# A change to a kernel

A Trainium2 kernel in Tile. Each change is traced through the code before it is run; then its result is given, and at the end why.

## The inputs

From the reference program:

~~~python
kernel_name = 'mk_cond_resid_d4_seqx_r2_8cd747'
~~~

The reference program's inputs, by name, type and shape:

~~~text
x: float32 [8, 512, 512]
cond_1024: float32 [8, 512]
mask_Bx1x1xS_ff0: float32 [8, 1, 1, 512]
L0_cond_w_W: float32 [1024, 1024]
L0_cond_w_b: float32 [1024]
L0_cond_wx_W: float32 [512, 512]
L0_cond_wx_b: float32 [512]
L0_cond_wh_W: float32 [512, 512]
L0_cond_wh_b: float32 [512]
L1_cond_Wx: float32 [512, 512]
L1_cond_Wh: float32 [512, 512]
L1_cond_b: float32 [512]
L2_cond_Wx: float32 [512, 512]
L2_cond_Wh: float32 [512, 512]
L2_cond_b: float32 [512]
L3_cond_c_attn_w: float32 [512, 1536]
L3_cond_c_attn_b: float32 [1536]
L3_cond_c_proj_w: float32 [512, 512]
L3_cond_c_proj_b: float32 [512]
L3_cond_uk_w: float32 [512, 512]
L3_cond_uk_b: float32 [512]
L3_cond_uv_w: float32 [512, 512]
L3_cond_uv_b: float32 [512]
~~~

## The kernel

This version passes the check below. Parts that the changes do not touch are left out, as marked.

~~~python
import math
from contextlib import ExitStack
import concourse.bass as bass
import concourse.tile as tile
from concourse import mybir
from concourse.masks import make_identity
from concourse._compat import with_exitstack
F32 = mybir.dt.float32
BF16 = mybir.dt.bfloat16
AF = mybir.ActivationFunctionType
ALU = mybir.AluOpType
AX = mybir.AxisListType
PSUM = bass.MemoryType.PSUM
P = 128
D = 512
KC = D // P
BP = 32
G = 4
OFF = (0, 2 * G + 1, 5 * G + 1)
AHEAD = G + 1
NS = 5
# ... lines 22 to 27 stand in the diff
def cond_residual_kernel(
    ctx: ExitStack,
    tc: tile.TileContext,
    x_blocks: bass.AP,
    cond: bass.AP,
    cond_t: bass.AP,
    mask: bass.AP,
    mask_t: bass.AP,
    w_w: bass.AP,
    w_b: bass.AP,
# ... lines 38 to 56 left out
):
    nc = tc.nc
    NB, _, _, B, TB = x_blocks.shape
    T = NB * TB
    NQ = T // P
    assert B * TB == P
    const = ctx.enter_context(tc.tile_pool(name="const", bufs=1))
    big = ctx.enter_context(tc.tile_pool(name="big", bufs=1))
    ident = const.tile([P, P], F32, name="ident")
    make_identity(nc, ident)
    ct = const.tile([P, KC, B], F32, name="ct")
    for j in range(KC):
# ... lines 69 to 75 stand in the diff
        wpool = rec.enter_context(tc.tile_pool(name="wrec", bufs=1))
# ... lines 77 to 90 stand in the diff
        def split(parts, w, r, sub):
            nc.scalar.copy(parts[:, 0, :], upper(w))
            sub.tensor_tensor(r, w, parts[:, 0, :], ALU.subtract)
            nc.scalar.copy(parts[:, 1, :], upper(r))
# ... lines 95 to 100 stand in the diff
            for j in range(KC):
                nc.sync.dma_start(
                    x[j * BP : (j + 1) * BP],
                    x_blocks[n].rearrange("(c a) j b t -> j a c b t", c=KC)[j],
                )
            xb[n] = xpool.tile([P, KC, TB, B], F32, tag="xb", name=f"xb{n}")
            nc.scalar.copy(xb[n].rearrange("p c t b -> p c b t"), x)
        load_x(0)
        for c in range(KC):
# ... lines 110 to 116 stand in the diff
            split(v0[:, c], w[:, 0 : 2 * D], r[:, 0 : 2 * D], nc.vector)
            split(v0o[:, c], w[:, 2 * D :], r[:, 2 * D :], nc.vector)
        load_x(1)
# ... lines 120 to 126 stand in the diff
        bias12 = wpool.tile([P, 2, KC], F32, name="bias12")
        bh = wpool.tile([P, KC], F32, name="bh")
        def load_bias(to, ap):
            for j in range(KC):
                nc.scalar.dma_start(
                    to[j * BP : (j + 1) * BP, :],
                    ap[j * P : (j + 1) * P].rearrange("(c a) -> a c", c=KC),
                )
        load_bias(bias0[:, 0:KC], w_b[0:D])
        load_bias(bias0[:, KC : 2 * KC], w_b[D:])
        load_bias(bias0[:, 2 * KC :], wx_b)
        load_bias(bh, wh_b)
        for l, ap in enumerate((b1, b2)):
            for u in range(2):
                q = 2 * l + u
                for v in range(2):
                    j = 2 * v + u
                    nc.scalar.dma_start(
                        bias12[q * BP : (q + 1) * BP, v, :],
                        ap[j * P : (j + 1) * P].rearrange("(c a) -> a c", c=KC),
                    )
        s0, s12 = [], []
        for i in range(2):
            s0.append(wpool.tile([P, 3 * KC, B, NS], F32, name=f"s0_{i}"))
            s12.append(wpool.tile([P, 2 * KC, B, NS], F32, name=f"s12_{i}"))
# ... lines 152 to 162 stand in the diff
            h12.append(wpool.tile([P, 2, KC, B, 4], F32, name=f"h12_{i}"))
            nc.vector.memset(h0[i], 0.0)
            nc.vector.memset(h12[i], 0.0)
        def part(h, i):
            return h[..., i]
        def top(h, i):
            return h.bitcast(BF16)[..., 2 * i + 1]
# ... lines 170 to 181 stand in the diff
            for l in range(2):
                nc.vector.tensor_copy(part(h12[i][:, l], 0), ct)
            for l in range(2):
                rest(nc.vector, h12[i][:, l])
        pg, raw = {}, {}
        def chunk_of(l, s):
            at = s - OFF[l] + AHEAD
            return at - at % G, at % G
        def tokens(t, c):
            return xb[t // TB][:, c, t % TB : t % TB + G, :].rearrange("p t b -> p (t b)")
# ... lines 192 to 215 left out
        def given(s, first):
# ... lines 217 to 219 left out
            i, n, ps = (0, 3, slice(0, P)) if first else (1, 2, rows_of(layers))
            to = gpool.tile([P, n * KC, G * B], F32, tag=f"raw{i}", name=f"raw{i}_{s}")
            raw[i, s] = to
            nc.vector.transpose(to[ps].rearrange("p c r -> p (c r)"), pg[i][ps])
        def place(s, layers):
# ... lines 225 to 227 left out
            if layers[0] == 0:
# ... lines 229 to 231 left out
                ):
                    bias = bias0[:, k].unsqueeze(2).to_broadcast([P, k.stop - k.start, B])
                    nc.gpsimd.tensor_tensor(to, share[:, k], bias, ALU.add)
            else:
                ps = rows_of(layers)
                bias = bias12[ps].rearrange("p v c -> p (v c)").unsqueeze(2)
# ... lines 238 to 252 left out
        def stream12(out, h, layers):
            for c in range(KC):
                for i in range(3):
                    for l in layers:
                        w = v12[:, l - 1, c, i].rearrange("p (v u n) -> p u v n", v=2, u=2)
                        for u in range(2):
                            q = 2 * (l - 1) + u
                            nc.tensor.matmul(
                                out[q * BP : (q + 1) * BP, :].rearrange("r (v n) -> r v n", v=2),
# ... lines 262 to 265 left out
        def turned(to, p):
            nc.vector.transpose(
                to[:, :, :, 0 : NS - 1], p.rearrange("p (k b i) -> p k b i", b=B, i=NS - 1)
            )
        def summed(to, parts):
# ... lines 271 to 276 stand in the diff
            later = [l for l in now if l]
            old0, new0 = h0[s % 2], h0[(s + 1) % 2]
            old12, new12 = h12[s % 2], h12[(s + 1) % 2]
            if 0 in now:
                ph = pst.tile([P, 2 * P], F32, tag="ph", name=f"ph_{s}")
                po = pst.tile([P, P], F32, tag="po", name=f"po_{s}")
                stream(ph, old0, v0, 2)
                stream(po, old0, v0o, 1)
            if 0 in given_to:
                give0(s)
            give12(s, [l for l in given_to if l])
# ... lines 288 to 293 stand in the diff
                    return sp.tile([P, n, B], F32, tag=name, name=f"{name}_{s}")
                def scan(to, q, ab):
                    to, q, ab = (x.rearrange("p c b i -> p (c b i)") for x in (to, q, ab))
# ... lines 297 to 318 stand in the diff
                place(s + 1, [l for l in nxt if l])
# ... lines 320 to 325 stand in the diff
                s_ = sp.tile([P, 2 * KC, B], F32, tag="s_", name=f"s_{s}")
                summed(s_[ps], s12[s % 2][ps])
                for l in later:
                    fr = rows_of([l])
                    for v in range(2):
                        nc.scalar.activation(
                            part(new12[v * 2 * BP : (v + 1) * 2 * BP, l - 1], 0),
                            s_[fr, v * KC : (v + 1) * KC],
                            AF.Tanh,
                        )
                rest(nc.gpsimd, new12 if len(later) == 2 else new12[:, later[0] - 1])
# ... lines 337 to 346 stand in the diff
            for s in range(-AHEAD, T + OFF[2]):
                n, at = divmod(s + AHEAD + 2 * G, TB)
# ... lines 349 to 468 stand in the diff
        nc.gpsimd.tensor_scalar(parts, upper(mb), nth[:, 0:1], None, ALU.mult)
        nc.gpsimd.tensor_tensor(r2, r1, upper(r1), ALU.subtract)
        nc.gpsimd.tensor_scalar(r1, upper(r1), nth[:, 1:2], None, ALU.mult)
# ... lines 472 to 479 stand in the diff
        nc.vector.memset(wt, 0.0)
        to = tails[b % 2]
        for m in range(NQ - 1):
            n = (m + 1) * P
            top = a2.tile([P, 2], F32, tag="top", name=f"top_{b}_{m}")
# ... lines 485 to 492 stand in the diff
            nc.gpsimd.tensor_copy(
                to[:, m + 1 :, (m + 1) * HG : (m + 2) * HG],
                ec[:, m + 1 :].unsqueeze(2).to_broadcast([P, NQ - 1 - m, HG]),
            )
        mk[b] = parts, masked, ntail, wt
    def values(b):
        p = wtile(f"pl_{b}")
# ... lines 500 to 506 stand in the diff
            return ap.rearrange("p (c i a) -> p c i a", c=KC, i=HG)
# ... lines 508 to 542 stand in the diff
                out.rearrange("(j c a) b t -> j c a b t", j=KC, c=KC)[j, c, :, b, :],
                res[j * BP : (j + 1) * BP, :],
            )
    def open_scores(g):
        b, c = divmod(g, KC)
# ... lines 548 to 554 stand in the diff
        p = p[:, 0 : NQ * HG].rearrange("p (m i) -> p m i", m=NQ)
        nc.vector.tensor_copy(simg, p)
        nleast = a2.tile([P, NQ, HG], F32, tag="nleast", name=f"nleast_{g}")
        ntail = mk[b][2].unsqueeze(2).to_broadcast([P, NQ, HG])
        nc.vector.scalar_tensor_tensor(nleast, simg, -1.0, ntail, ALU.mult, ALU.min)
        ntop = a2.tile([P, NQ, HG], F32, tag="ntop", name=f"ntop_{g}")
        den = a2.tile([P, NQ, HG], F32, tag="den", name=f"den_{g}")
        st[g] = simg, nleast, ntop, den
    def scores(g, m):
        b, c = divmod(g, KC)
        parts, masked = mk[b][0:2]
        _, nleast, ntop, den = st[g]
        n, qs = (m + 1) * P, slice(m * P, (m + 1) * P)
        pairs = []
        for h in range(0, HG, 2):
# ... lines 570 to 576 stand in the diff
            pairs.append((h, s))
        for h, s in pairs:
            nc.vector.copy_predicated(
                s[:, :, m * P : n], unseen.unsqueeze(1).to_broadcast([P, 2, P]),
                masked[:, qs].unsqueeze(1).to_broadcast([P, 2, P]),
            )
            top = a3.tile([P, 2], F32, tag="rtop", name=f"rtop_{g}_{m}_{h}")
            nc.vector.tensor_reduce(top, s[:, :, 0:n], AX.X, ALU.max)
            nc.vector.scalar_tensor_tensor(
                ntop[:, m, h : h + 2], top, -1.0, nleast[:, m, h : h + 2], ALU.mult, ALU.min
# ... lines 587 to 593 stand in the diff
        b = g // KC
        simg, _, ntop, den = st[g]
        two = a2.tile([P, 2, NQ, HG], F32, tag="two", name=f"two_{g}")
        nc.gpsimd.tensor_tensor(two[:, 0], simg, ntop, ALU.add)
        ntail = mk[b][2].unsqueeze(2).to_broadcast([P, NQ, HG])
        nc.gpsimd.tensor_tensor(two[:, 1], ntop, ntail, ALU.subtract)
        st["two", g] = two
    def shares_exp(g):
        two = st["two", g]
        nc.scalar.activation(two, two, AF.Exp)
        den, wt = st[g][3], mk[g // KC][3].unsqueeze(2).to_broadcast([P, NQ, HG])
        more = a2.tile([P, NQ, HG], F32, tag="more", name=f"more_{g}")
        nc.gpsimd.tensor_tensor(more, two[:, 1], wt, ALU.mult)
        nc.gpsimd.tensor_tensor(den, den, two[:, 0], ALU.add)
        nc.gpsimd.tensor_tensor(den, den, more, ALU.add)
    def divide(g):
        den, two = st[g][3], st["two", g]
# ... lines 611 to 621 stand in the diff
                x[:, m, (m + 1) * HG : (m + 2) * HG], two[:, 1, m], den[:, m], ALU.mult
# ... lines 623 to 633 stand in the diff
            for i in range(HG):
# ... lines 635 to 715 stand in the diff
    ("Wx1", "L1_cond_Wx"), ("Wh1", "L1_cond_Wh"), ("b1", "L1_cond_b"),
    ("Wx2", "L2_cond_Wx"), ("Wh2", "L2_cond_Wh"), ("b2", "L2_cond_b"),
    ("attn_w", "L3_cond_c_attn_w"), ("attn_b", "L3_cond_c_attn_b"),
    ("proj_w", "L3_cond_c_proj_w"), ("proj_b", "L3_cond_c_proj_b"),
    ("uk_wT", "L3_cond_uk_w"), ("uk_b", "L3_cond_uk_b"),
    ("uv_wT", "L3_cond_uv_w"), ("uv_b", "L3_cond_uv_b"),
]
def kernel(**inputs):
# ... lines 724 to 731 left out
    B, T, _ = x.shape
    TB = P // B
# ... lines 734 to 746 left out
    for name, a in laid.items():
        a = _np.ascontiguousarray(a)
        arrays[f"in_{name}_dram"] = a
        args.append(
            nc.dram_tensor(
# ... lines 752 to 754 left out
    args.append(nc.dram_tensor("out_dram", (D, B, T), F32, kind="ExternalOutput").ap())
# ... lines 756 to 759 left out
~~~

## The check

Each version is built for the chip and then run in the instruction-level simulator with its race detector on. The run must end, and the outputs must be finite and agree with the reference within bounds. A version can fail by a data race, a semaphore race, a deadlock, NaN or inf, wrong values, a read of memory that it has not written, or a refusal by the build. The simulator fills memory that was never written with NaN and refuses most reads of bytes that still belong to an earlier tile. Tile gives a tile its slot at its first write; tiles of one tag take their slots in the order in which the code first writes them, while other ready work may be reordered; a deadlock over slots is found when the kernel is built.

## Change 1, to the kernel above

~~~diff
--- before.py
+++ after.py
@@ -22,6 +22,7 @@
 HEADS = 16
 HD = D // HEADS
 HG = P // HD
+BLOCKS = [64] * 7 + [32, 16, 16]
 MASK_OUT = -10000.0
 LOWEST = -3.0e38
 @with_exitstack
@@ -69,7 +70,104 @@
         nc.sync.dma_start(
             ct[j * BP : (j + 1) * BP], cond_t.rearrange("(c a) j b -> j a c b", c=KC)[j]
         )
-    x3 = const.tile([P, KC, B, T], F32, name="x3")
+    dram = ctx.enter_context(tc.tile_pool(name="dram", bufs=1, space=bass.MemoryType.DRAM))
+    x_out = dram.tile([KC, P, B, T], F32, name="x_out")
+    qk_out = dram.tile([2, KC, P, B, T], F32, name="qk_out")
+    v_out = dram.tile([B, T, D], F32, name="v_out")
+    qscale = 1.0 / math.sqrt(HD)
+    bcol = const.tile([P, 5, KC], F32, name="bcol")
+    mt = const.tile([P, NQ, B], F32, name="mt")
+    unseen = const.tile([P, P], mybir.dt.int32, name="unseen")
+    nth = const.tile([P, 3], F32, name="nth")
+    three = const.tile([P, P], BF16, name="three")
+    ri = const.tile([BP, HG], F32, name="ri")
+    kb = const.tile([P, KC, B, HG], F32, name="kb")
+    OFFS = [m * (m + 1) // 2 * P for m in range(NQ + 1)]
+    made = {}
+    def setup_biases():
+        for i, ap in (
+            (0, attn_b[0:D]), (1, attn_b[D : 2 * D]), (3, uk_b), (4, attn_b[2 * D : 3 * D])
+        ):
+            nc.sync.dma_start(bcol[:, i, :], ap.rearrange("(c p) -> p c", p=P))
+        for j in range(KC):
+            nc.sync.dma_start(
+                bcol[j * BP : (j + 1) * BP, 2, :],
+                proj_b[j * P : (j + 1) * P].rearrange("(c a) -> a c", c=KC),
+            )
+        nc.gpsimd.tensor_scalar(bcol[:, 0, :], bcol[:, 0, :], qscale, None, ALU.mult)
+    def setup(psum, tag):
+        room_a = big.tile([P, KC * 3 * D], F32, tag="bigA", name="room_a")
+        room_b = big.tile([P, KC * 3 * D], F32, tag="bigB", name="room_b")
+        w_proj = room_a[:, 0 : KC * D].rearrange("p (k n) -> p k n", k=KC)
+        w_uku = room_b[:, 0 : 2 * KC * D].rearrange("p (i k n) -> p i k n", i=2, k=KC)
+        more = KC * D
+        vimg = room_a[0:B, more : more + D]
+        pick = room_a[0:B, more + D : more + D + B * BP].rearrange("p (b r) -> p b r", b=B)
+        small = room_a[:, more + 2 * D : more + 3 * D]
+        buv, bv = (room_a[0:B, more + i * D : more + (i + 1) * D] for i in (3, 4))
+        for j in range(KC):
+            for i, ap in enumerate((uk_wt, uv_wt)):
+                nc.sync.dma_start(
+                    w_uku[j * BP : (j + 1) * BP, i],
+                    ap.rearrange("(j c a) n -> j a c n", j=KC, c=KC)[j],
+                )
+        nc.sync.dma_start(buv, uv_b.partition_broadcast(B))
+        nc.sync.dma_start(bv, attn_b[2 * D : 3 * D].partition_broadcast(B))
+        nc.sync.dma_start(mt, mask_t)
+        for k in range(KC):
+            for c in range(KC):
+                nc.sync.dma_start(
+                    w_proj[:, k, c * P : (c + 1) * P].rearrange("p (j a) -> p j a", j=KC),
+                    proj_w[k * P : (k + 1) * P].rearrange("p (j c a) -> p j c a", j=KC, c=KC)[
+                        :, :, c
+                    ],
+                )
+        seen = small[:, 0:P]
+        nc.gpsimd.memset(seen, 0.0)
+        nc.gpsimd.affine_select(
+            out=seen, in_=seen, pattern=[[-1, P]], compare_op=ALU.is_ge, fill=1.0, base=0,
+            channel_multiplier=1,
+        )
+        nc.vector.tensor_copy(unseen, seen)
+        nc.vector.tensor_reduce(
+            nth, ident.rearrange("p (q r) -> p r q", q=KC)[:, 0:3, :], AX.X, ALU.add
+        )
+        one = small[:, P : P + 1]
+        nc.vector.tensor_reduce(one, nth, AX.X, ALU.add)
+        nc.vector.tensor_copy(three, one.to_broadcast([P, P]))
+        quad = small[:, P + HG : P + 2 * HG]
+        nc.vector.tensor_reduce(
+            quad, ident.rearrange("p (q r) -> p q r", q=HG), AX.X, ALU.add
+        )
+        nc.vector.tensor_reduce(
+            ri, ident[0:BP, 0:BP].rearrange("p (n i) -> p i n", i=HG), AX.X, ALU.add
+        )
+        nc.vector.memset(pick, 0.0)
+        nc.vector.tensor_copy(
+            pick[:, :, 0:HG], ident[0:B, 0:B].unsqueeze(2).to_broadcast([B, B, HG])
+        )
+        for c in range(KC):
+            pk = psum.tile([P, D], F32, tag=tag, name=f"pk_{c}")
+            for k in range(KC):
+                nc.tensor.matmul(
+                    pk[:, 0:B], w_uku[:, 0, k, c * P : (c + 1) * P], ct[:, k, :],
+                    start=(k == 0), stop=(k == KC - 1),
+                )
+            kimg = small[:, P + (c + 2) * B : P + (c + 3) * B]
+            nc.vector.tensor_scalar(kimg, pk[:, 0:B], bcol[:, 3, c : c + 1], None, ALU.add)
+            nc.vector.tensor_tensor(
+                kb[:, c], kimg.unsqueeze(2).to_broadcast([P, B, HG]),
+                quad.unsqueeze(1).to_broadcast([P, B, HG]), ALU.mult,
+            )
+        pi = psum.tile([P, D], F32, tag=tag, name="pi")
+        for k in range(KC):
+            nc.tensor.matmul(
+                pi[0:B, :], ct[:, k, :], w_uku[:, 1, k, :], start=(k == 0), stop=(k == KC - 1)
+            )
+        nc.vector.tensor_tensor(vimg, pi[0:B, :], buv, ALU.add)
+        nc.vector.tensor_tensor(vimg, vimg, bv, ALU.subtract)
+        nc.vector.tensor_scalar(mt, mt, LOWEST, None, ALU.max)
+        made.update(w_proj=w_proj, vimg=vimg, pick=pick, room_b=room_b)
     def rows(ap, c):
         return ap.rearrange("(j c a) n -> j c a n", j=KC, c=KC)[:, c]
     with ExitStack() as rec:
@@ -77,14 +175,18 @@
         gpool = rec.enter_context(tc.tile_pool(name="gx", bufs=2))
         xpool = rec.enter_context(tc.tile_pool(name="xb", bufs=5))
         sp = rec.enter_context(tc.tile_pool(name="step", bufs=2))
+        stg = rec.enter_context(tc.tile_pool(name="stg", bufs=1))
+        xo = rec.enter_context(tc.tile_pool(name="xo", bufs=3))
+        ev = rec.enter_context(tc.tile_pool(name="ev", bufs=2))
         pst = rec.enter_context(tc.tile_pool(name="pst", bufs=1, space=PSUM))
+        psq = rec.enter_context(tc.tile_pool(name="psq", bufs=2, space=PSUM))
         psg = rec.enter_context(tc.tile_pool(name="psg", bufs=1, space=PSUM))
         v0 = big.tile([P, KC, 3, 2 * D], BF16, tag="bigB", name="v0")
         v0o = wpool.tile([P, KC, 3, D], BF16, name="v0o")
         v12 = wpool.tile([P, 2, KC, 3, D], BF16, name="v12")
         w0x = big.tile([P, KC, 3 * D], F32, tag="bigA", name="w0x")
         w12x = wpool.tile([P, 2, KC, D], F32, name="w12x")
-        stage = x3.rearrange("p c b t -> p (c b t)").rearrange("p (c i n) -> p c i n", c=KC, i=2)
+        w_qkv = wpool.tile([P, KC, 3 * D], F32, name="w_qkv")
         def load_rows(eng, to, ap, c):
             for j in range(KC):
                 eng.dma_start(to[j * BP : (j + 1) * BP, :], rows(ap, c)[j])
@@ -95,6 +197,13 @@
             sub.tensor_tensor(parts[:, 2, :], r, parts[:, 1, :], ALU.subtract)
         def upper(ap):
             return ap.bitcast(BF16).rearrange("p (n two) -> p n two", two=2)[:, :, 1]
+        def load_qkv():
+            setup_biases()
+            for j in range(KC):
+                nc.sync.dma_start(
+                    w_qkv[j * BP : (j + 1) * BP],
+                    attn_w.rearrange("(j c a) n -> j a c n", j=KC, c=KC)[j],
+                )
         xb = {}
         def load_x(n):
             x = xpool.tile([P, KC, B, TB], F32, tag="xin", name=f"xin{n}", bufs=2)
@@ -110,7 +219,8 @@
             load_rows(nc.sync, w0x[:, c, 0 : 2 * D], w_w[0:D, :], c)
             load_rows(nc.scalar, w0x[:, c, 2 * D :], wx_w, c)
         for c in range(KC):
-            w, r = (stage[:, c, i, 0 : 3 * D] for i in range(2))
+            stage = stg.tile([P, 2, 3 * D], F32, tag="stage", name=f"stage_{c}")
+            w, r = stage[:, 0], stage[:, 1]
             load_rows(nc.sync, w[:, 0:D], wh_w, c)
             load_rows(nc.sync, w[:, D : 2 * D], w_w[D:, 0:D], c)
             load_rows(nc.scalar, w[:, 2 * D :], w_w[D:, D:], c)
@@ -120,7 +230,8 @@
         for i, (wx, wh) in enumerate(((wx1, wh1), (wx2, wh2))):
             for c in range(KC):
                 load_rows(nc.sync, w12x[:, i, c, :], wx, c)
-                w, r = (stage[:, c, k, i * D : (i + 1) * D] for k in range(2))
+                stage = stg.tile([P, 2, 3 * D], F32, tag="stage", name=f"stage_{i}_{c}")
+                w, r = stage[:, 0, 0:D], stage[:, 1, 0:D]
                 load_rows(nc.sync, w, wh, c)
                 split(v12[:, i, c], w, r, nc.gpsimd)
         bias0 = wpool.tile([P, 3 * KC], F32, name="bias0")
@@ -152,11 +263,11 @@
             nc.vector.tensor_copy(
                 s0[i][:, 0:KC, :, NS - 1], bh.unsqueeze(2).to_broadcast([P, KC, B])
             )
-        sh, gates = [], []
+        sh = []
+        gates = wpool.tile([P, KC, B, 2], F32, name="gates")
+        nc.vector.memset(gates, 0.0)
         for i in range(2):
             sh.append(wpool.tile([P, 2 * KC, B, 2], F32, name=f"sh_{i}"))
-            gates.append(wpool.tile([P, KC, B, 2], F32, name=f"gates_{i}"))
-            nc.vector.memset(gates[i], 0.0)
         h0, h12 = [], []
         for i in range(2):
             h0.append(wpool.tile([P, KC, B, 4], F32, name=f"h0_{i}"))
@@ -170,12 +281,9 @@
         def half(h, c):
             h = h[:, c].rearrange("p b i -> p (b i)").bitcast(BF16)
             return h.rearrange("p (n two) -> p n two", two=2)[:, :, 1]
-        def rest(eng, h, pairs=None):
-            first, upper0 = part(h, 0), top(h, 0)
-            if pairs is not None:
-                first, upper0 = pairs[..., 1], pairs.bitcast(BF16)[..., 3]
-            eng.tensor_tensor(part(h, 1), first, upper0, ALU.subtract)
-            eng.tensor_tensor(part(h, 2), part(h, 1), top(h, 1), ALU.subtract)
+        def rest(eng, h):
+            for i in range(2):
+                eng.tensor_tensor(part(h, i + 1), part(h, i), top(h, i), ALU.subtract)
         for i in range(2):
             nc.vector.tensor_copy(part(h0[i], 0), ct)
             rest(nc.vector, h0[i])
@@ -271,6 +379,73 @@
             nc.vector.tensor_reduce(to, parts, AX.X, ALU.add)
         def live(s):
             return [l for l in range(3) if 0 <= s - OFF[l] < T]
+        block, pieces, evict = {}, [], []
+        def place_of(t):
+            n, t0 = next((n, sum(BLOCKS[:n])) for n in range(len(BLOCKS)) if t < sum(BLOCKS[: n + 1]))
+            if t == t0:
+                block[n] = xo.tile([P, KC, B, BLOCKS[0]], F32, tag="xo", name=f"xo_{n}")
+            return packed(n)[:, :, :, t - t0]
+        def packed(n):
+            x = block[n].rearrange("p c b t -> p (c b t)")
+            return x[:, 0 : KC * B * BLOCKS[n]].rearrange("p (c b t) -> p c b t", c=KC, b=B)
+        def product(n, name, operands, width, done):
+            ps = []
+            step = min(width, 2 * P)
+            for at in range(0, width, step):
+                for k in range(KC):
+                    def piece(at=at, k=k):
+                        if not ps:
+                            ps.append(psq.tile([P, D], F32, tag="q", name=f"pq_{name}"))
+                        lhs, rhs = operands(k)
+                        nc.tensor.matmul(
+                            ps[0][:, at : at + step], lhs, rhs[:, at : at + step],
+                            start=(at == 0 and k == 0), stop=(k == KC - 1),
+                            skip_group_check=True,
+                        )
+                        if at + step == width and k == KC - 1:
+                            evict.append(lambda: done(ps[0][:, 0:width]))
+                    pieces.append(piece)
+        def finish(n):
+            t0, size = sum(BLOCKS[:n]), BLOCKS[n]
+            x = packed(n)
+            tokens = x.rearrange("p c b t -> p c (b t)")
+            for c in range(KC):
+                nc.sync.dma_start(x_out[c, :, :, t0 : t0 + size], x[:, c])
+            for c in range(KC):
+                for i in range(2):
+                    def done(p, c=c, i=i):
+                        e = ev.tile([P, D], F32, tag="e", name=f"e_{n}_{c}_{i}")
+                        nc.scalar.activation(
+                            e[:, 0 : B * size], p, AF.Identity,
+                            bias=bcol[:, i, c : c + 1], scale=(qscale, 1.0)[i],
+                        )
+                        nc.sync.dma_start(
+                            qk_out[i, c, :, :, t0 : t0 + size],
+                            e[:, 0 : B * size].rearrange("p (b t) -> p b t", b=B),
+                        )
+                    col = i * D + c * P
+                    product(
+                        n, f"{n}_{c}_{i}",
+                        lambda k, col=col: (w_qkv[:, k, col : col + P], tokens[:, k]),
+                        B * size, done,
+                    )
+            per = P // size
+            for b in range(0, B, per):
+                def done(p, b=b):
+                    e = ev.tile([P, D], F32, tag="e", name=f"ev_{n}_{b}")
+                    nc.scalar.copy(e, p)
+                    for i in range(per):
+                        nc.sync.dma_start(
+                            v_out[b + i, t0 : t0 + size, :], e[i * size : (i + 1) * size, :]
+                        )
+                product(
+                    n, f"{n}_v{b}",
+                    lambda k, b=b: (tokens[:, k, b * size : b * size + P], w_qkv[:, k, 2 * D :]),
+                    D, done,
+                )
+        def take(count):
+            for _ in range(min(count, len(pieces))):
+                pieces.pop(0)()
         def turn(s):
             now, nxt = live(s), live(s + 1)
             given_to = [l for l in range(3) if 0 <= chunk_of(l, s)[0] < T]
@@ -288,6 +463,7 @@
             if later:
                 p12 = pst.tile([P, 2 * P], F32, tag="p12", name=f"p12_{s}")
                 stream12(p12, old12, later)
+            take((1 + s % 2) if s < T else 6)
             if 0 in now:
                 parts = s0[s % 2]
                 def small(name, n=KC):
@@ -297,22 +473,20 @@
                     nc.vector.tensor_tensor_scan(to, q, ab, 0.0, ALU.mult, ALU.add)
                 so, og = small("so"), small("og")
                 mem = sp.tile([P, KC, B, 2], F32, tag="mem", name=f"mem_{s}")
-                last = sp.tile([P, KC, B, 2], F32, tag="last", name=f"last_{s}")
-                last_h = sp.tile([P, KC, B, 2], F32, tag="last_h", name=f"last_h_{s}")
+                th, keep, drop = small("th"), small("keep"), small("drop")
                 hm = sh[s % 2]
                 turned(parts[:, 0 : 2 * KC], ph)
                 summed(hm[..., 0], parts[:, 0 : 2 * KC])
-                nc.scalar.activation(gates[0][..., 1], hm[:, KC:, :, 0], AF.Sigmoid)
+                nc.scalar.activation(gates[..., 1], hm[:, KC:, :, 0], AF.Sigmoid)
                 turned(parts[:, 2 * KC : 3 * KC], po)
                 summed(so, parts[:, 2 * KC : 3 * KC])
                 nc.scalar.activation(og, so, AF.Sigmoid)
-                scan(mem, gates[0], hm[:, 0:KC])
-                nc.scalar.activation(last[..., 0], mem[..., 1], AF.Tanh)
-                nc.gpsimd.tensor_tensor(last[..., 1], og, part(old0, 0), ALU.mult)
-                nc.vector.tensor_scalar(gates[1][..., 1], og, -1.0, 1.0, ALU.mult, ALU.add)
-                scan(last_h, gates[1], last)
-                nc.scalar.copy(part(new0, 0), last_h[..., 1])
-                rest(nc.vector, new0, last_h)
+                scan(mem, gates, hm[:, 0:KC])
+                nc.scalar.activation(th, mem[..., 1], AF.Tanh)
+                nc.gpsimd.tensor_tensor(keep, og, part(old0, 0), ALU.mult)
+                nc.vector.scalar_tensor_tensor(drop, og, 1.0, th, ALU.subtract, ALU.mult)
+                nc.vector.tensor_tensor(part(new0, 0), keep, drop, ALU.subtract)
+                rest(nc.vector, new0)
             if 0 in nxt:
                 place(s + 1, [0])
             if [l for l in nxt if l]:
@@ -320,6 +494,8 @@
             if 0 in now:
                 x = xb[s // TB][:, :, s % TB, :]
                 nc.gpsimd.tensor_tensor(x, x, part(new0, 0), ALU.add)
+            while evict:
+                evict.pop(0)()
             if later:
                 ps = rows_of(later)
                 turned(s12[s % 2][ps], p12[ps])
@@ -337,10 +513,13 @@
                 for l in later:
                     t = s - OFF[l]
                     x = xb[t // TB][:, :, t % TB, :]
-                    to = x if l == 1 else x3[:, :, :, t]
+                    to = x if l == 1 else place_of(t)
                     nc.gpsimd.tensor_tensor(to, x, part(new12[:, l - 1], 0), ALU.add)
             given(s, True)
             given(s, False)
+            n = next((n for n in range(len(BLOCKS)) if s - OFF[2] + 1 == sum(BLOCKS[: n + 1])), None)
+            if n is not None:
+                finish(n)
         with tc.manual_schedule(
             engines={nc.tensor.engine, nc.vector.engine, nc.scalar.engine, nc.gpsimd.engine}
         ):
@@ -349,120 +528,49 @@
                 if at == 0 and 1 < n < NB:
                     load_x(n)
                 turn(s)
+                if s == TB:
+                    load_qkv()
+                if s == T + 1:
+                    setup(psq, "q")
+            while pieces:
+                take(2 * KC)
+                while evict:
+                    evict.pop(0)()
     ap_ = ctx.enter_context(tc.tile_pool(name="attn", bufs=1))
     a2 = ctx.enter_context(tc.tile_pool(name="attn2", bufs=2))
     a3 = ctx.enter_context(tc.tile_pool(name="attn3", bufs=3))
     pss = ctx.enter_context(tc.tile_pool(name="pss", bufs=2, space=PSUM))
     pw = ctx.enter_context(tc.tile_pool(name="pw", bufs=3, space=PSUM))
     pav = ctx.enter_context(tc.tile_pool(name="pav", bufs=1, space=PSUM))
-    OFFS = [m * (m + 1) // 2 * P for m in range(NQ + 1)]
     GROUPS = B * KC
     def wtile(name):
         return pw.tile([P, D], F32, tag="w", name=name)
-    w_qkv = big.tile([P, KC, 3 * D], F32, tag="bigA", name="w_qkv")
-    room = big.tile([P, 3 * KC * D], F32, tag="bigB", name="room")
-    w_uku = room[:, 0 : 2 * KC * D].rearrange("p (i k n) -> p i k n", i=2, k=KC)
-    w_proj = ap_.tile([P, KC, D], F32, name="w_proj")
-    for j in range(KC):
-        quad = slice(j * BP, (j + 1) * BP)
-        nc.sync.dma_start(
-            w_qkv[quad], attn_w.rearrange("(j c a) n -> j a c n", j=KC, c=KC)[j]
-        )
-        for i, ap in enumerate((uk_wt, uv_wt)):
-            nc.scalar.dma_start(
-                w_uku[quad, i], ap.rearrange("(j c a) n -> j a c n", j=KC, c=KC)[j]
-            )
-    for k in range(KC):
-        for c in range(KC):
-            nc.sync.dma_start(
-                w_proj[:, k, c * P : (c + 1) * P].rearrange("p (j a) -> p j a", j=KC),
-                proj_w[k * P : (k + 1) * P].rearrange("p (j c a) -> p j c a", j=KC, c=KC)[:, :, c],
-            )
-    qscale = 1.0 / math.sqrt(HD)
-    bcol = ap_.tile([P, 4, KC], F32, name="bcol")
-    for i, ap in ((0, attn_b[0:D]), (1, attn_b[D : 2 * D]), (3, uk_b)):
-        nc.sync.dma_start(bcol[:, i, :], ap.rearrange("(c p) -> p c", p=P))
-    for j in range(KC):
-        nc.sync.dma_start(
-            bcol[j * BP : (j + 1) * BP, 2, :],
-            proj_b[j * P : (j + 1) * P].rearrange("(c a) -> a c", c=KC),
-        )
-    nc.vector.tensor_scalar(bcol[:, 0, :], bcol[:, 0, :], qscale, None, ALU.mult)
-    bv = ap_.tile([P, D], F32, name="bv")
-    nc.sync.dma_start(bv, attn_b[2 * D : 3 * D].partition_broadcast(P))
-    buv = ap_.tile([B, D], F32, tag="res", name="buv")
-    nc.sync.dma_start(buv, uv_b.partition_broadcast(B))
-    mt = ap_.tile([P, NQ, B], F32, name="mt")
-    nc.sync.dma_start(mt, mask_t)
-    nc.vector.tensor_scalar(mt, mt, LOWEST, None, ALU.max)
-    unseen = ap_.tile([P, P], mybir.dt.int32, name="unseen")
-    seen = ap_.tile([P, P], F32, tag="mb", name="seen")
-    nc.gpsimd.memset(seen, 0.0)
-    nc.gpsimd.affine_select(
-        out=seen, in_=seen, pattern=[[-1, P]], compare_op=ALU.is_ge, fill=1.0, base=0,
-        channel_multiplier=1,
-    )
-    nc.vector.tensor_copy(unseen, seen)
-    nth = ap_.tile([P, 3], F32, name="nth")
-    nc.vector.tensor_reduce(
-        nth, ident.rearrange("p (q r) -> p r q", q=KC)[:, 0:3, :], AX.X, ALU.add
-    )
-    three = ap_.tile([P, P], BF16, name="three")
-    one = a2.tile([P, 1], F32, tag="one", name="one")
-    nc.vector.tensor_reduce(one, nth, AX.X, ALU.add)
-    nc.vector.tensor_copy(three, one.to_broadcast([P, P]))
-    quad_of = ap_.tile([P, HG], F32, name="quad_of")
-    nc.vector.tensor_reduce(
-        quad_of, ident.rearrange("p (q r) -> p q r", q=HG), AX.X, ALU.add
-    )
-    ri = ap_.tile([BP, HG], F32, name="ri")
-    nc.vector.tensor_reduce(
-        ri, ident[0:BP, 0:BP].rearrange("p (n i) -> p i n", i=HG), AX.X, ALU.add
-    )
-    pick = ap_.tile([B, B, BP], F32, name="pick")
-    nc.vector.memset(pick, 0.0)
-    nc.vector.tensor_copy(
-        pick[:, :, 0:HG], ident[0:B, 0:B].unsqueeze(2).to_broadcast([B, B, HG])
-    )
-    kb = ap_.tile([P, KC, B, HG], F32, name="kb")
-    for c in range(KC):
-        pk = wtile(f"pk_{c}")
-        for k in range(KC):
-            nc.tensor.matmul(
-                pk[:, 0:B], w_uku[:, 0, k, c * P : (c + 1) * P], ct[:, k, :],
-                start=(k == 0), stop=(k == KC - 1),
-            )
-        kimg = a2.tile([P, B], F32, tag="kimg", name=f"kimg_{c}")
-        nc.vector.tensor_scalar(kimg, pk[:, 0:B], bcol[:, 3, c : c + 1], None, ALU.add)
-        nc.vector.tensor_tensor(
-            kb[:, c], kimg.unsqueeze(2).to_broadcast([P, B, HG]),
-            quad_of.unsqueeze(1).to_broadcast([P, B, HG]), ALU.mult,
-        )
-    pi = wtile("pi")
-    for k in range(KC):
-        nc.tensor.matmul(
-            pi[0:B, :], ct[:, k, :], w_uku[:, 1, k, :], start=(k == 0), stop=(k == KC - 1)
-        )
-    vimg = ap_.tile([B, D], F32, name="vimg")
-    nc.vector.tensor_tensor(vimg, pi[0:B, :], buv, ALU.add)
-    prob = [ap_.tile([P, HG, OFFS[NQ]], F32, name="prob0")]
+    w_proj, vimg, pick, room = (made[x] for x in ("w_proj", "vimg", "pick", "room_b"))
+    prob = [ap_.tile([P, HG, OFFS[NQ]], F32, name=f"prob{i}") for i in range(2)]
     prob.append(room[:, 0 : HG * OFFS[NQ]].rearrange("p (i n) -> p i n", i=HG))
     r1, r2 = (room[:, HG * OFFS[NQ] + i * T : HG * OFFS[NQ] + (i + 1) * T] for i in range(2))
     extra, tails = [], []
-    for i in range(2):
+    for i in range(3):
         extra.append(ap_.tile([P, NQ, BP], F32, name=f"extra_{i}"))
         nc.vector.memset(extra[i], 0.0)
+    for i in range(2):
         tails.append(ap_.tile([P, NQ, BP], F32, name=f"tails_{i}"))
         nc.vector.memset(tails[i], 0.0)
-    qt = [ap_.tile([P, T], F32, name=f"qt_{c}") for c in range(KC)]
-    kt = [ap_.tile([P, T], F32, name=f"kt_{c}") for c in range(KC)]
-    ot = ap_.tile([P, KC, T], F32, name="ot")
-    vt, mk, st = {}, {}, {}
+    qkt, vt, xr, ot, mk, st = {}, {}, {}, {}, {}, {}
+    def load(b):
+        qkt[b] = a2.tile([P, 2, KC, T], F32, tag="qkt", name=f"qkt_{b}")
+        for i in range(2):
+            nc.sync.dma_start(qkt[b][:, i], qk_out[i, :, :, b, :].rearrange("c p t -> p c t"))
+        vt[b] = a2.tile([P, NQ, D], F32, tag="vt", name=f"vt_{b}")
+        nc.sync.dma_start(vt[b], v_out[b].rearrange("(m p) n -> p m n", p=P))
+    def load_tokens(b):
+        xr[b] = a2.tile([P, KC, T], F32, tag="xr", name=f"xr_{b}")
+        nc.sync.dma_start(xr[b], x_out[:, :, b, :].rearrange("c p t -> p c t"))
     def masks(b):
-        mb = ap_.tile([P, T], F32, tag="mb", name=f"mb_{b}")
+        mb = a2.tile([P, T], F32, tag="mb", name=f"mb_{b}")
         nc.sync.dma_start(mb, mask[b].partition_broadcast(P))
         nc.gpsimd.tensor_scalar(mb, mb, LOWEST, None, ALU.max)
-        parts = ap_.tile([P, T], BF16, tag="parts", name=f"parts_{b}")
+        parts = a2.tile([P, T], BF16, tag="parts", name=f"parts_{b}")
         def upper(t):
             return t.bitcast(BF16).rearrange("p (n two) -> p n two", two=2)[:, :, 1]
         nc.gpsimd.tensor_tensor(r1, mb, upper(mb), ALU.subtract)
@@ -472,8 +580,11 @@
         nc.gpsimd.tensor_tensor(parts, parts, r1, ALU.add)
         nc.gpsimd.tensor_scalar(r2, r2, nth[:, 2:3], None, ALU.mult)
         nc.gpsimd.tensor_tensor(parts, parts, r2, ALU.add)
-        masked = ap_.tile([P, T], F32, tag="masked", name=f"masked_{b}")
+        masked = a2.tile([P, T], F32, tag="masked", name=f"masked_{b}")
         nc.gpsimd.tensor_scalar(masked, mb, MASK_OUT, None, ALU.add)
+        mk[b] = parts, masked, mb
+    def beyond(b):
+        parts, masked, mb = mk[b]
         ntail = a2.tile([P, NQ], F32, tag="ntail", name=f"ntail_{b}")
         nc.vector.memset(ntail, -LOWEST)
         wt = a2.tile([P, NQ], F32, tag="wt", name=f"wt_{b}")
@@ -485,8 +596,9 @@
             nc.vector.tensor_reduce(top[:, 0:1], mb[:, n:], AX.X, ALU.max)
             nc.vector.tensor_scalar(top[:, 1:2], top[:, 0:1], -1.0, None, ALU.mult)
             nc.vector.tensor_scalar(ntail[:, m : m + 1], top[:, 1:2], MASK_OUT, None, ALU.subtract)
+            rest = ap_.tile([P, T], F32, tag="rest", name=f"rest_{b}_{m}")
             nc.scalar.activation(
-                r1[:, n:], mb[:, n:], AF.Exp, bias=top[:, 1:2], accum_out=wt[:, m : m + 1]
+                rest[:, n:], mb[:, n:], AF.Exp, bias=top[:, 1:2], accum_out=wt[:, m : m + 1]
             )
             ec = a2.tile([P, NQ], F32, tag="ec", name=f"ec_{b}_{m}")
             nc.scalar.activation(ec[:, m + 1 :], mt[:, m + 1 :, b], AF.Exp, bias=top[:, 1:2])
@@ -500,7 +612,7 @@
         nc.tensor.matmul(p[0:BP, :], pick[:, b, :], vimg, start=True, stop=False)
         for l in range(1, NQ):
             nc.tensor.matmul(
-                p[0:BP, :], tails[b % 2][:, l, :], vt[b, l], start=False, stop=(l == NQ - 1)
+                p[0:BP, :], tails[b % 2][:, l, :], vt[b][:, l], start=False, stop=(l == NQ - 1)
             )
         v = ap_.tile([BP, D], F32, tag="vl", name=f"vl_{b}")
         def by_head(ap):
@@ -508,35 +620,16 @@
         own = ri.unsqueeze(1).unsqueeze(3).to_broadcast([BP, KC, HG, HD])
         nc.vector.tensor_tensor(by_head(v), by_head(p[0:BP, :]), own, ALU.mult)
         st["v", b] = v
-    def make_qk(b, c, i):
-        p = wtile(f"p{'qk'[i]}_{b}_{c}")
-        col = i * D + c * P
-        for k in range(KC):
-            nc.tensor.matmul(
-                p, w_qkv[:, k, col : col + P], x3[:, k, b, :], start=(k == 0), stop=(k == KC - 1)
-            )
-        nc.scalar.activation(
-            (qt, kt)[i][c], p, AF.Identity, bias=bcol[:, i, c : c + 1], scale=(qscale, 1.0)[i]
-        )
-    def make_v(b, m):
-        p = wtile(f"pv_{b}_{m}")
-        for k in range(KC):
-            nc.tensor.matmul(
-                p, x3[:, k, b, m * P : (m + 1) * P], w_qkv[:, k, 2 * D :],
-                start=(k == 0), stop=(k == KC - 1),
-            )
-        vt[b, m] = a2.tile([P, D], F32, tag=f"vt{m}", name=f"vt_{b}_{m}")
-        nc.vector.tensor_tensor(vt[b, m], p, bv, ALU.add)
     def make_out(b, c):
         p = wtile(f"po_{b}_{c}")
         for k in range(KC):
             nc.tensor.matmul(
-                p, w_proj[:, k, c * P : (c + 1) * P], ot[:, k, :],
+                p, w_proj[:, k, c * P : (c + 1) * P], ot[b][:, k, :],
                 start=(k == 0), stop=(k == KC - 1),
             )
-        res = ap_.tile([P, T], F32, tag="res", name=f"res_{b}_{c}")
+        res = a2.tile([P, T], F32, tag="res", name=f"res_{b}_{c}")
         nc.vector.scalar_tensor_tensor(
-            res, p, bcol[:, 2, c : c + 1], x3[:, c, b, :], ALU.add, ALU.add
+            res, p, bcol[:, 2, c : c + 1], xr[b][:, c, :], ALU.add, ALU.add
         )
         for j in range(KC):
             nc.sync.dma_start(
@@ -548,7 +641,7 @@
         p = wtile(f"pim_{g}")
         for m in range(NQ):
             nc.tensor.matmul(
-                p[:, m * HG : (m + 1) * HG], qt[c][:, m * P : (m + 1) * P], kb[:, c, b, :],
+                p[:, m * HG : (m + 1) * HG], qkt[b][:, 0, c, m * P : (m + 1) * P], kb[:, c, b, :],
                 start=(m == 0), stop=(m == NQ - 1), skip_group_check=True,
             )
         simg = a2.tile([P, NQ, HG], F32, tag="simg", name=f"simg_{g}")
@@ -570,7 +663,9 @@
             s = pss.tile([P, 2, D], F32, tag="s", name=f"s_{g}_{m}_{h}")
             for i in range(2):
                 hs = slice((h + i) * HD, (h + i + 1) * HD)
-                nc.tensor.matmul(s[:, i, 0:n], qt[c][hs, qs], kt[c][hs, 0:n], start=True, stop=False)
+                nc.tensor.matmul(
+                    s[:, i, 0:n], qkt[b][hs, 0, c, qs], qkt[b][hs, 1, c, 0:n], start=True, stop=False
+                )
             for i in range(2):
                 hs = slice((h + i) * HD, (h + i + 1) * HD)
                 nc.tensor.matmul(s[:, i, 0:n], three[hs, :], parts[hs, 0:n], start=False, stop=True)
@@ -587,7 +682,7 @@
             )
             for i in range(h, h + 2):
                 nc.scalar.activation(
-                    prob[g % 2][:, i, OFFS[m] : OFFS[m + 1]], s[:, i - h, 0:n], AF.Exp,
+                    prob[g % 3][:, i, OFFS[m] : OFFS[m + 1]], s[:, i - h, 0:n], AF.Exp,
                     bias=ntop[:, m, i : i + 1], accum_out=den[:, m, i : i + 1],
                 )
     def shares(g):
@@ -611,11 +706,11 @@
         nc.vector.reciprocal(den, den)
         for m in range(NQ):
             n = (m + 1) * P
-            p = prob[g % 2][:, :, OFFS[m] : OFFS[m + 1]]
+            p = prob[g % 3][:, :, OFFS[m] : OFFS[m + 1]]
             nc.gpsimd.tensor_tensor(
                 p, p, den[:, m, :].unsqueeze(2).to_broadcast([P, HG, n]), ALU.mult
             )
-        x = extra[g % 2]
+        x = extra[g % 3]
         nc.gpsimd.tensor_tensor(x[:, :, 0:HG], two[:, 0], den, ALU.mult)
         for m in range(NQ - 1):
             nc.gpsimd.tensor_tensor(
@@ -623,11 +718,6 @@
             )
     def sums(g, between):
         b, c = divmod(g, KC)
-        px = wtile(f"px_{g}")
-        for m in range(NQ):
-            nc.tensor.transpose(px[0:BP, m * P : (m + 1) * P], extra[g % 2][:, m, :], ident)
-        xt = ap_.tile([BP, T], F32, tag="xt", name=f"xt_{g}")
-        nc.scalar.copy(xt, px[0:BP, :])
         av = pav.tile([P, T], F32, tag="av", name=f"av_{g}")
         blocks = [(m, l) for m in range(NQ) for l in range(m + 1)]
         def add_values(m, l, pt):
@@ -635,81 +725,86 @@
                 ch = c * P + i * HD
                 nc.tensor.matmul(
                     av[i * HD : (i + 1) * HD, m * P : (m + 1) * P],
-                    vt[b, l][:, ch : ch + HD], pt[:, i, :],
+                    vt[b][:, l, ch : ch + HD], pt[:, i, :],
                     start=(m == 0), stop=False, skip_group_check=True,
                 )
-        last = None
+        px = wtile(f"px_{g}")
+        for m in range(NQ):
+            nc.tensor.transpose(px[0:BP, m * P : (m + 1) * P], extra[g % 3][:, m, :], ident)
+        xt = ap_.tile([BP, T], F32, tag="xt", name=f"xt_{g}")
+        nc.scalar.copy(xt, px[0:BP, :])
+        late = []
         for k, (m, l) in enumerate(blocks):
             tr = pw.tile([P, HG, P], F32, tag="w", name=f"tr_{g}_{k}")
-            at = OFFS[m] + l * P
+            off = OFFS[m] + l * P
             for i in range(HG):
-                nc.tensor.transpose(tr[:, i, :], prob[g % 2][:, i, at : at + P], ident)
-            pt = a2.tile([P, HG, P], F32, tag="pt", name=f"pt_{g}_{k}")
-            if k % 2:
+                nc.tensor.transpose(tr[:, i, :], prob[g % 3][:, i, off : off + P], ident)
+            pt = a3.tile([P, HG, P], F32, tag="pt", name=f"pt_{g}_{k}")
+            if k in (1, 3, 5, 8):
+                nc.scalar.copy(pt, tr)
+            else:
                 nc.vector.tensor_copy(pt, tr)
-            else:
-                nc.scalar.copy(pt, tr)
-            if last:
-                add_values(*last)
-            last = m, l, pt
+            late.append((m, l, pt))
             between(k)
-        add_values(*last)
+            if k >= 2:
+                add_values(*late.pop(0))
+        while late:
+            add_values(*late.pop(0))
         nc.tensor.matmul(
             av, st["v", b][:, c * P : (c + 1) * P], xt, start=False, stop=True,
             skip_group_check=True,
         )
-        nc.scalar.copy(ot[:, c, :], av)
-    def fill(b, c):
         if c == 0:
-            return [lambda k=k: make_out(b - 1, k) for k in range(KC)] if b else []
-        if b + 1 == B:
-            return []
-        n = b + 1
-        return {
-            1: [lambda: make_qk(n, 0, 0), lambda: make_qk(n, 0, 1), lambda: make_v(n, 0),
-                lambda: make_v(n, 1)],
-            2: [lambda: make_qk(n, 1, 0), lambda: make_qk(n, 1, 1), lambda: make_v(n, 2),
-                lambda: make_v(n, 3)],
-            3: [lambda: make_qk(n, 2, 0), lambda: make_qk(n, 2, 1), lambda: make_qk(n, 3, 0),
-                lambda: make_qk(n, 3, 1)],
-        }[c]
+            ot[b] = a2.tile([P, KC, T], F32, tag="ot", name=f"ot_{b}")
+        nc.scalar.activation(ot[b][:, c, :], av, AF.Identity, bias=bcol[:, 4, c : c + 1])
+    def run(g):
+        b, c = divmod(g, KC)
+        ahead = g + 2 if g + 2 < GROUPS else None
+        if ahead is not None:
+            open_scores(ahead)
+        def between(k):
+            if ahead is not None and k in (0, 2, 4, 6):
+                scores(ahead, NQ - 1 - k // 2)
+            if g + 1 < GROUPS:
+                if k == 0:
+                    shares(g + 1)
+                if k == 1:
+                    shares_exp(g + 1)
+                if k == 2:
+                    divide(g + 1)
+            if k == 8 and g >= 0 and b:
+                make_out(b - 1, c)
+            if g >= 0 and b + 1 < B:
+                if c == 0 and k == 1:
+                    load(b + 1)
+                if c == 0 and k == 3:
+                    masks(b + 1)
+                if c == 1 and k == 1:
+                    beyond(b + 1)
+                if c == 3 and k == 9:
+                    values(b + 1)
+            if c == 1 and k == 1 and g >= 0:
+                load_tokens(b)
+        if g >= 0:
+            sums(g, between)
+        else:
+            for k in range(10):
+                between(k)
     with tc.manual_schedule(
         engines={nc.tensor.engine, nc.vector.engine, nc.scalar.engine, nc.gpsimd.engine}
     ):
+        load(0)
         masks(0)
+        beyond(0)
+        open_scores(0)
+        for m in reversed(range(NQ)):
+            scores(0, m)
+        run(-1)
+        values(0)
+        for g in range(GROUPS):
+            run(g)
         for c in range(KC):
-            make_qk(0, c, 0)
-            make_qk(0, c, 1)
-            make_v(0, c)
-        for g in range(-1, GROUPS):
-            b, c = divmod(g, KC)
-            more = fill(b, c) if g >= 0 else []
-            if g >= 0 and c == 0:
-                values(b)
-            nxt = g + 1 < GROUPS
-            if nxt:
-                open_scores(g + 1)
-            for i, m in enumerate(reversed(range(NQ))):
-                if nxt:
-                    scores(g + 1, m)
-                if i < len(more):
-                    more[i]()
-            if nxt:
-                shares(g + 1)
-            if c == 2 and b + 1 < B:
-                masks(b + 1)
-            def between(k, nxt=nxt, g=g):
-                if nxt and k == 2:
-                    shares_exp(g + 1)
-                if nxt and k == 4:
-                    divide(g + 1)
-            if g >= 0:
-                sums(g, between)
-            else:
-                between(2)
-                between(4)
-        for k in range(KC):
-            make_out(B - 1, k)
+            make_out(B - 1, c)
 _NAMES = [
     ("w_W", "L0_cond_w_W"), ("w_b", "L0_cond_w_b"), ("wx_W", "L0_cond_wx_W"),
     ("wx_b", "L0_cond_wx_b"), ("wh_W", "L0_cond_wh_W"), ("wh_b", "L0_cond_wh_b"),
~~~

### Trace

1. Hunks, in order.
   - `BLOCKS` is added.
   - `x3` goes; three DRAM tiles, constants, `setup_biases` and `setup` arrive. `setup` reuses tags `bigA`/`bigB`.
   - New pools are `stg` (1), `xo` (3), `ev` (2) and PSUM `psq` (2). `w_qkv` moves into `wrec`, and `stage` becomes a pool tile.
   - `load_qkv` is added, `gates` becomes one tile, and `rest` loses `pairs`.
   - `place_of`, `product`, `finish` and `take` are added.
   - In `turn`, the second scan becomes keep/drop, and the queue is drained by `take` and `evict`.
   - Attention loads from DRAM; `prob` and `extra` rotate by three; mask work is split into `masks` and `beyond`; `bv` moves to the output; `run` replaces the old loop.

2. Sizes. `pg` rows of `G * B` turned in 32-blocks, and `ph` of 2P columns read as (k, b, 4), give B = 8, TB = 16, T = 512, NQ = 4. The sum of `BLOCKS` is 448+32+16+16 = 512.

3. Does recurrence space fit? `x3` freed 4·8·512·4 = 65536 bytes. `w_qkv` 24576 + `stg` 12288 + `xo` 24576 + `ev` 4096 = 65536. The constants add about 1.5 KiB, while `last`, `last_h` and one `gates` leave. The printed tiles add up to: const 2208, big 49152, wrec 88704, gx 5120, xb/xin 14336, step 2304, then 12288+24576+4096, in all 202784. The usable space is about 208 KiB. It fits.

4. Does attention space fit? const+big 51360. `attn`: two `prob` 40960, extras and tails 2560, `rest`/`vl`/`xt` 6144, so 49664. `attn2`: `qkt` 32768, `vt`, `xr` and `ot` 16384 each, `mb`, `masked` and `res` 4096 each, `parts` 2048, small ones about 1.2 KiB, so about 97.4 KB. `attn3`: about 6.2 KB. The total is near 204700. It fits. `room` holds 6144 floats: 5120 for `prob[2]`, then `r1` and `r2` of 512 each, exactly full.

5. PSUM. `pst` takes three banks and `psq` two; `psg`'s tags are in omitted lines, though `given` names two of them. `pss` 4 + `pw` 3 + `pav` 1 is unchanged.

6. Product flags. Width 512 is done in two steps of 256 with `start=(at == 0 and k == 0)`. Does the second half accumulate on stale data? The Trainium skill's PSUM page says the first flag clears the bits of the whole bank, so the first write at 256 overwrites. Each tile has its own bank. Closed.

7. Does a piece read an `xo` slot after it is given away? A 64-block has 8·2·4 + 4·2·4 = 96 pieces, and 64 turns at 1 or 2 take 96. `finish(0)` is at s = 84, its pieces go in 85..148, and `finish(1)` is at 148. Near the end, block 6 finishes at 468; turns 469..511 take 65; 512..516 take 30, so 95. `xo_9` reuses block 6's slot, first written at s = 517 by `place_of`, and `take(6)` earlier in that turn emits piece 96. Closed by one piece.

8. Does every piece get emitted? Block 7's 48 end in turn 525, block 8's 40 in 531; block 9 is queued at 532 and drained by `while pieces`, evictions included. All columns of `x_out`, `qk_out` and `v_out` are written before `load(0)`; they are pool tiles, so their reads are ordered by tracked accesses.

9. Slots of `q` with `take(6)`. Turn 517 finishes a v product, does a 4-piece product, and starts a third; the first's eviction comes later in the turn. Is that a cycle? TensorE waits at the third's first matmul. ScalarE's eviction needs only finished matmuls, and ScalarE work ahead of it uses `p12`, streamed before `take`. `ev` slots wait only on DMAs. The wait resolves.

10. `setup(psq, "q")` after turn 513. By then 65+12 = 77 pieces are done: 64 qk, one v product, and 5 of 8 of the next, so one `q` slot is held open. Do `pk_0..pk_3, pi` need it? Slots come from a free pool, so `pk_0` takes the other one, is read by VectorE, freed, and reused by `pk_1`. Strict rotation would make `pk_1` wait for matmuls behind it on TensorE. Free allocation closes this, but it is the narrowest place.

11. `room_a`/`room_b` take over `w0x` and `v0`. Layer 0 streams end at s = 511 and its given chunks earlier; `setup` comes after 513. Sub-ranges 0:2048, 2048, 2560, 3072, 3584 and 4096 do not overlap. `kimg` ends at column 176 of `small`. `bcol` columns are loaded at s = 16, before the first `finish`.

12. Gate arithmetic. `drop = (og - 1) * th`; `keep - drop` = og·old + (1−og)·th, the same value as the removed scan. `gates[..., 0]` stays zero from the memset. `rest` reads `part(new0, 0)` after it is written.

13. v rows: for size 64, `per` = 2 and lhs columns run from b·64 to b·64+128; rows i·64 go to batch b+i. Sizes 32 and 16 give 4 and 8. Correct.

14. `bv` is left out of `vt` and subtracted from `vimg`, then added by `bcol[:, 4, c]` on `av`. Probabilities, image share and tail (`more` in `den`) sum to one, so the result agrees. Column c·P+p matches `ch = c * P + i * HD`.

15. Attention order. `beyond(b+1)` runs at c = 1, while `open_scores` first needs `mk[b+1][2]` at c = 2. `qkt` for b+1 displaces b−1, whose scores ended in run (b−1, 1). `xr` and `ot` displace b−2, finished at `make_out(b-2, 3)`. `scores(g+2)` writes `prob[(g+2)%3]`, last read in `sums(g-1)`. `den`, `simg` and `two` need only two live tiles. `pt` has three slots, and `add_values(k-3)` is emitted at k−1.

16. `values(b+1)` at c = 3, k = 9 writes `vl` (one slot) before the code's last read of `vl_b`, the final `av` matmul. Cycle? VectorE waits for that matmul. Ahead of it TensorE needs `pt_7..9`, copied before `between(9)`, and `xt`, copied earlier. Nothing there needs later VectorE work, and the key `("v", b)` still names the old tile. It resolves.

17. New operands: GpSimd touches only SBUF (`keep`, `bcol`, `place_of`). PSUM is evicted by ScalarE or VectorE with at most one PSUM tensor input. DMAs use SBUF and DRAM only.

18. Weighing. The riskiest accesses are the `q` tiles during `setup` and `vl`'s early write; the first closes by free-slot allocation, the second because the final matmul depends on nothing queued behind the VectorE write. No wrong value or unwritten read was found. The forecast is a pass, with a slot deadlock as the main remaining risk.

Verdict before the run: it passes the check (chance of passing: 75 in 100).

### Result

The version passed the check. It also gave the right result on a Trainium2 chip.

## Why change 1 passed

A near version deadlocked:

~~~text
DeadlockException: Deadlock detected!
Tile room_b_98438 (needed by I-98439, InstDMACopy from kernel.py::110) is waiting for a slot of tag 'bigB' of pool 'big' (bufs=1); all of that tag's slots are held by v0_113.
Tile room_a_98437 (needed by I-98447, InstDMACopy from kernel.py::114) is waiting for a slot of tag 'bigA' of pool 'big' (bufs=1); all of that tag's slots are held by w0x_116.
Tile xo_8_96383 (needed by I-96384, InstTensorTensor from kernel.py::517) is waiting for a slot of tag 'xo' of pool 'xo' (bufs=2); all of that tag's slots are held by xo_6_77830, xo_7_90203.
If the tiles on a line above must be live at the same time, raise bufs= for their tag or give some of them another tag.
[cut]
~~~

From that version to this one:

~~~diff
--- before.py
+++ after.py
@@ -177,5 +177,5 @@
         sp = rec.enter_context(tc.tile_pool(name="step", bufs=2))
         stg = rec.enter_context(tc.tile_pool(name="stg", bufs=1))
-        xo = rec.enter_context(tc.tile_pool(name="xo", bufs=2))
+        xo = rec.enter_context(tc.tile_pool(name="xo", bufs=3))
         ev = rec.enter_context(tc.tile_pool(name="ev", bufs=2))
         pst = rec.enter_context(tc.tile_pool(name="pst", bufs=1, space=PSUM))
~~~

The tightest place is the reuse of `xo` slots over the short blocks at the end. Block 6 is queued at s = 468 with 96 matmul pieces. `take((1 + s % 2) if s < T else 6)` emits 65 of them in turns 469 to 511 and 30 in 512 to 516. With `bufs=3`, `xo_9` is the tile that needs block 6's slot. Its first write is at s = 517, and that turn's `take(6)`, placed before `place_of`, emits the 96th piece. Every read of `xo_6` then stands ahead of the write.

With `bufs=2`, `xo_8` needs that slot at s = 501. Turns 469 to 501 have emitted only 50 pieces, so 46 reads come later in TensorE's order. The message names this: `xo_8_96383` waits while `xo_6_77830, xo_7_90203` hold both slots. GpSimd stops at that add, so the next turn's `keep` on GpSimd, and the state that later streams need, likely never come, and TensorE never reaches the pieces. The `room_a` and `room_b` waits follow, since `v0` and `w0x` still have readers.

The deciding rule, from the message and the code: a slot is free only after all its tile's readers, and the code fixes when they are emitted.

The trace in hindsight. Step 7 decided it: its 96, 65, 30 and "Closed by one piece" recount exactly, and it names the tag that deadlocks with one buffer fewer. The space totals of steps 3 and 4, the piece counts of step 8 and the `pt` order of step 15 also recount. Step 18 ranked the `q` tiles and `vl` as riskiest, while the near run broke at `xo`. The pass settles the open doubts on `q` during `setup`, on the early `vl` write, and on space and banks, where the omitted tiles of `psg` were left open.

To carry over. When a queue of deferred matmuls reads pool tiles, count by hand how many pieces are emitted before the first write of the tile reusing each slot. Do it at the tail too, where shorter blocks arrive faster than the queue drains.
